# A change to a kernel

A Trainium2 kernel in raw Bass. Each change is traced through the code before it is run; then its result is given, and at the end why.

## The inputs

The reference program's inputs, by name, type and shape:

~~~text
x: float32 [32, 64, 288]
cond_1152: float32 [32, 288]
L0_cond_P: float32 [288, 64]
L0_cond_W: float32 [2016, 288]
L0_cond_b: float32 [2016]
L1_cond_W_qkv: float32 [288, 864]
L1_cond_b_qkv: float32 [864]
L1_cond_W_proj: float32 [288, 288]
L1_cond_b_proj: float32 [288]
L1_cond_W_fc1: float32 [288, 1152]
L1_cond_b_fc1: float32 [1152]
L1_cond_W_fc2: float32 [1152, 288]
L1_cond_b_fc2: float32 [288]
L1_cond_W_ada: float32 [288, 1728]
L1_cond_b_ada: float32 [1728]
~~~

## The kernel

This version passes the check below. Parts that the changes do not touch are left out, as marked.

~~~python
from contextlib import ExitStack
from math import factorial
import numpy as np
import concourse.bass as bass
from concourse import mybir
ALU = mybir.AluOpType
ACT = mybir.ActivationFunctionType
AX = mybir.AxisListType
F32 = mybir.dt.float32
B, L, C = 32, 64, 288
H, DH = 16, 18
D = 64
FF = 4 * C
KC, NK = 96, C // 96
NP = B // 2
G = 2
NG = NP // G
GT = G * 128
NF = FF // 128
HEADS = ((0, 6), (6, 11), (11, 16))
WHOLE, PAIRS = (slice(0, GT),), (slice(0, 128), slice(128, GT))
HP = 6 * DH
PIECES = ((0, 0, 6), (1, 6, 8), (1, 8, 11), (2, 11, 16))
VW = DH + 1
SQUARINGS = 9
TERMS = 5
LN_EPS = 1e-6
GELU_C = float(np.sqrt(2.0 / np.pi))
GELU_A = 0.044715
C_ID = 0
# ... lines 31 to 33 left out
C_NGT = C_M2 + 32
C_LE = C_NGT + 64
C_LV = C_LE + 64
C_LVT = C_LV + 6 * 64
C_HALF = C_LVT + 6 * 64
# ... lines 39 to 41 left out
C_ONES = C_N2I + 128
C_HM = C_ONES + B
NCONST = C_HM + 6
E_STAGES = 1 + (TERMS - 1) + 1 + SQUARINGS
E_FIRST = 16
E_OUTS = [4] + (TERMS - 2) * [1] + [3, 1] + (SQUARINGS - 1) * [3] + [1]
SKEW_AT = 5
ADA_AT = 11
FOLD_AT = 9
def E_BEFORE(j):
    return max(0, j - E_FIRST) * 4 * E_STAGES // (D - E_FIRST)
def E_ACT(stage, q):
    return 4 * sum(E_OUTS[:stage]) + (q + 1) * E_OUTS[stage]
# ... lines 55 to 72 left out
    for at, value in ((C_4I, 4), (C_2I, 2), (C_N2I, -2)):
# ... lines 74 to 78 left out
def cond_block_kernel(nc, x, xT, condT, PT_, Wfold, bfold, Wada, bada_col, bada_gate, Wq, Wk, bq, bk,
                      Wv, bv, Wp, bp, Wf1, bf1, Wf2, bf2, consts, scratch, gate_scratch, out):
    with ExitStack() as ctx:
        def sb(name, shape):
            return ctx.enter_context(nc.sbuf_tensor(name, shape, F32))
        def sem(name):
            return ctx.enter_context(nc.semaphore(name))
        ps = ctx.enter_context(nc.psum_tensor("ps", [128, 8, 512], F32))
        cst = sb("cst", [128, NCONST])
        xs = sb("xs", [128, NP, C])
        wq = sb("wq", [KC, NK, C])
        wk = sb("wk", [KC, NK, C])
# ... lines 91 to 97 left out
        bf1s = sb("bf1s", [128, NF])
        gate_a = sb("gate_a", [128, NP, C])
        adaT = sb("adaT", [KC, 4, NK, B])
        bac = sb("bac", [KC, 4, NK])
# ... lines 102 to 105 left out
        eT = sb("eT", [KC, NK, B])
        areaA = sb("areaA", [128, NK * NP * 128 + 768])
        xTs = areaA[0:KC, 0:NK * 2048].rearrange("p (k t) -> p k t", k=NK)
        hx = areaA[:, 0:NF * GT].rearrange("p (n t) -> p n t", n=NF)
# ... lines 110 to 118 left out
        bfs = areaC[0:1, NK * 2048:NK * 2048 + 2048]
        gate_m = areaC[:, 0:NP * C].rearrange("p (n c) -> p n c", n=NP)
        XY = areaC[:, NP * C:NP * C + 2048].rearrange("p (n s j) -> p n s j", n=NP, s=2)
        XD = areaB[:, 0:2048].rearrange("p (n b j) -> p n b j", n=NP, b=2)
        BD = areaB[:, 2048:4096].rearrange("p (n b j) -> p n b j", n=NP, b=2)
        areaD = sb("areaD", [128, 2048])
        Fm = areaD[:, 0:1024].rearrange("p (n j) -> p n j", n=NP)
        Am = areaD[:, 1024:2048].rearrange("p (n j) -> p n j", n=NP)
        Vb = areaD[:, 0:G * 8 * 4 * VW].rearrange("p (g n b v) -> p g n b v", g=G, n=8, b=2)
        oN = areaD[:, 1216:1216 + G * C].rearrange("p (g c) -> p g c", g=G)
        areaE = sb("areaE", [128, 2048])
        zT = areaE[:, 0:1024].rearrange("p (n t) -> p n t", n=NP)
        qT = areaE[0:HP, 0:3 * GT].rearrange("p (c t) -> p c t", c=3)
        kD = [a[0:HP].rearrange("p (r t) -> p r t", t=GT)
              for a in (areaC[:, NP * C:NP * C + 1536], areaC[:, NP * C + 1536:NP * C + 2816], areaE[:, 768:2048])]
        vB = areaD[:, 0:512]
        Ft = areaE[:, 0:1024].rearrange("p (n j) -> p n j", n=NP)
        cI = areaE[:, 1024:1664].rearrange("p (k s j) -> p k s j", k=TERMS, s=2)
        Zl = areaE[0:D, 1664:2048].rearrange("p (l j) -> p l j", l=6)
        AT = sb("AT", [D, C + 1])
# ... lines 139 to 141 left out
        TAU = sb("TAU", [D, D])
# ... lines 143 to 145 left out
        NB = sb("NB", [D, D])
        tauc = sb("tauc", [D, 1])
        Vn = sb("Vn", [KC, NK, D])
        Z = sb("Z", [D, 2, D])
        Ztl = sb("Ztl", [D, 6, D])
        X = sb("X", [D, 2, D])
        P = sb("P", [D, 2, D])
        tV = sb("tV", [D, D])
        Fq = sb("Fq", [D, 2, D])
        Us = sb("Us", [KC, NK, D])
        Ut = sb("Ut", [128, C])
        hT = sb("hT", [KC, NK, GT])
        xn = sb("xn", [128, G, C])
# ... lines 159 to 176 left out
        s_am, e_pe, e_act = sem("s_am"), sem("e_pe"), sem("e_act")
        s_z, s_zs, s_w, s_ws, s_xr, s_xrs = (sem(n) for n in ("s_z", "s_zs", "s_w", "s_ws", "s_xr", "s_xrs"))
        dch = sem("dch")
        a_st, a_rs, a_xn, a_T, a_mod, a_hT = (sem(n) for n in ("a_st", "a_rs", "a_xn", "a_T", "a_mod", "a_hT"))
        a_Q, a_q, a_K, a_k, a_V, a_v = (sem(n) for n in ("a_Q", "a_q", "a_K", "a_k", "a_V", "a_v"))
# ... lines 182 to 191 left out
        def _(sp):
# ... lines 193 to 223 left out
            for g, tile in enumerate((gate_a, gate_m)):
                rows = gate_scratch.rearrange("(n b) g c -> g b n c", b=2)[g]
                for b in range(2):
                    sp.dma_start(tile[64 * b:64 * b + 64], rows[b].unsqueeze(0).broadcast_to([L, NP, C])
                                 ).then_inc(ld_g, 16)
            with sp.Fori(0, NG - 1) as u:
# ... lines 230 to 236 left out
        def _(pool):
# ... lines 238 to 245 left out
            pool.wait_ge(ld_f, 64)
            m1 = cst[:, C_M1:C_M1 + 32].unsqueeze(1).broadcast_to([128, NP, 32])
            m2 = cst[:, C_M2:C_M2 + 32].unsqueeze(1).broadcast_to([128, NP, 32])
            t1, t2 = XY[:, :, 0, 0:32], XY[:, :, 1, 0:32]
            pool.tensor_tensor(t1, Fm[:, :, 0:32], m1, ALU.mult).then_inc(s_mk, 1)
# ... lines 251 to 266 left out
            for q in range(4):
                pool.wait_ge(e_act, E_ACT(E_STAGES - 1, q))
                for b in range(2):
                    at = slice(64 * b, 64 * b + 64)
                    pool.tensor_tensor(BD[at, 4 * q:4 * q + 4, b], XY[at, 4 * q:4 * q + 4, 0],
                                       XY[at, 4 * q:4 * q + 4, 1], ALU.add).then_inc(e_sum, 1)
                    pool.wait_ge(e_sum, 2 * q + b + 1)
# ... lines 274 to 281 left out
            def rstd(stat, done, n):
                pool.wait_ge(stat, n)
                pool.tensor_tensor(rs[:], ve[:], cst[:, C_HALF:C_HALF + G], ALU.pow).then_inc(done, 1)
            def shift(mod, done, n, which, g):
                pool.wait_ge(mod, n)
                pool.tensor_tensor(hT[:].rearrange("p k (b t) -> p k b t", b=4),
                                   hT[:].rearrange("p k (b t) -> p k b t", b=4),
                                   adaT[:, which, :, bass.ds(4 * g, 4)].unsqueeze(3).broadcast_to([KC, NK, 4, L]),
                                   ALU.add).then_inc(done, 1)
            def residual(yready, done, n, g, gate):
                pool.wait_ge(yready, n)
                pool.tensor_tensor(tp[:], tp[:], gate[:, bass.ds(G * g, G)], ALU.mult).then_inc(done, 1)
                pool.wait_ge(done, 2 * n)
                pool.tensor_tensor(xs[:, bass.ds(G * g, G)], xs[:, bass.ds(G * g, G)], tp[:], ALU.add).then_inc(done, 1)
# ... lines 296 to 299 left out
            def step(g, prev, nxt, nxt2):
                if nxt:
                    shift(a_mod, a_hT, g + 2, 0, g + 1)
                if nxt2:
                    rstd(a_st, a_rs, g + 3)
                if prev:
                    residual(a_y, a_res, g, g - 1, gate_a)
# ... lines 307 to 314 left out
            def mstep(u, prev, nxt, nxt2):
                if nxt:
                    shift(m_mod, m_hT, u + 2, 2, u + 1)
                if nxt2:
                    rstd(m_st, m_rs, u + 3)
                if prev:
                    residual(m_y, m_res, u, u - 1, gate_m)
                else:
                    residual(a_y, a_res, NG, NG - 1, gate_a)
# ... lines 324 to 335 left out
        def _(act):
            act.wait_ge(ld_c, 16)
            nc.scalar.activation(eT[:], cT[:], ACT.Exp, scale=-1.0).then_inc(s_exp, 1)
            def skew_out():
                act.wait_ge(s_vps, 1)
                nc.scalar.activation(vB, ps[:, 0, :], ACT.Copy, scale=1.0 / (1 << SQUARINGS)).then_inc(s_vsb, 1)
            def ada_out(a):
                if a == 0:
                    act.wait_ge(s_ada, 1)
                    act.wait_ge(s_b1, 2)
                for k in range(NK):
                    at = 32 * (NK * a + k)
                    nc.scalar.activation(adaT[:, a, k], ps[0:KC, 4, at:at + 32], ACT.Identity,
                                         bias=bac[:, a, k:k + 1]).then_inc(s_adas, 1)
            def gates_out():
                act.wait_ge(s_gps, 1)
                nc.scalar.activation(gates[:], ps[0:2 * B, 5, 0:C], ACT.Copy).then_inc(s_gsb, 1)
            def exp_out(stage, q):
# ... lines 354 to 356 left out
                def diagonal(tile, half):
                    for b in range(2):
                        at = slice(64 * b, 64 * b + 64)
                        nc.scalar.activation(tile[at, quarter, b], half[at], ACT.Copy,
                                             scale=2.0 if stage == TERMS - 1 else 1.0).then_inc(e_act, 1)
                if stage == 0:
                    src = ps[:, q, 0:4 * D].rearrange("p (n j) -> p n j", n=4)
                    for s in range(2):
                        coef = float((-1) ** TERMS / factorial(2 * TERMS + s))
                        nc.scalar.activation(XY[:, quarter, s], src, ACT.Copy, scale=coef).then_inc(e_act, 1)
                    diagonal(BD, src)
                elif stage == TERMS - 1:
                    nc.scalar.activation(XY[:, quarter], src, ACT.Copy, scale=2.0).then_inc(e_act, 1)
                    diagonal(XD, src[:, :, 0])
                elif stage == TERMS:
                    src = ps[:, q, 0:4 * D].rearrange("p (n j) -> p n j", n=4)
                    nc.scalar.activation(XY[:, quarter, 1], src, ACT.Copy, scale=-1.0).then_inc(e_act, 1)
                else:
                    nc.scalar.activation(XY[:, quarter], src, ACT.Copy).then_inc(e_act, 1)
                    if TERMS < stage < E_STAGES - 1:
                        diagonal(XD, src[:, :, 0])
            def skew_blocks(b):
                top, low = slice(64 * b, 64 * b + 32), slice(64 * b + 32, 64 * b + 64)
                nc.scalar.activation(Am[top, :, 32:64], Fm[top, :, 32:64], ACT.Copy).then_inc(s_ab, 1)
                nc.scalar.activation(Am[low, :, 0:32], Ft[low, :, 32:64], ACT.Copy, scale=-1.0).then_inc(s_ab, 1)
# ... lines 382 to 405 left out
            def q_out(n):
                act.wait_ge(a_Q, n)
                for c, (h0, h1) in enumerate(HEADS):
                    at = slice(0, DH * (h1 - h0))
                    nc.scalar.activation(qT[at, c], ps[at, 6 + c // 2, 256 * (c % 2):256 * (c % 2) + 256],
                                         ACT.Identity, bias=bqs[at, c:c + 1], scale=float(DH) ** -0.5).then_inc(a_q, 1)
            def ot_out(n):
                act.wait_ge(a_OT, n)
                for g in range(G):
                    nc.scalar.activation(oT[:, g].rearrange("p k t -> p (k t)"), ps[0:KC, 6 + g, 0:NK * 128],
                                         ACT.Copy).then_inc(a_ot, 1)
            def exps(n):
                for t in range(G):
                    act.wait_ge(a_sub, 4 * n - 2 + 2 * t)
                    nc.scalar.activation(Pm[:, t], Pm[:, t], ACT.Exp).then_inc(a_exp, 1)
            def pt_out(n):
                for i in range(4):
                    act.wait_ge(a_PT, 4 * n - 3 + i)
                    nc.scalar.activation(Pt[:, i // 2, i % 2].rearrange("p r m -> p (r m)"), ps[:, i, :],
                                         ACT.Copy).then_inc(a_pt, 1)
# ... lines 426 to 428 left out
            def step(g, prev, nxt):
                if prev:
                    ot_out(g)
                exps(g + 1)
                pt_out(g + 1)
                if nxt:
                    q_out(g + 2)
# ... lines 436 to 441 left out
            def mstep(u, prev, parts=WHOLE):
                if prev:
                    act.wait_ge(m_g, u)
                for j in range(5):
                    act.wait_ge(m_F, 5 * u + j + 1)
                    for c in range(2 * j, min(2 * j + 2, NF)):
                        ins = nc.scalar.activation(hs[:, c], ps[:, j % 4, 256 * (c % 2):256 * (c % 2) + 256],
                                                   ACT.Square, bias=bf1s[:, c:c + 1])
                    ins.then_inc(m_sq, 1)
                for part, tok in enumerate(parts):
                    act.wait_ge(m_in, 2 * u + 2 + 2 * part)
                    nc.scalar.activation(hs[:, :, tok], hs[:, :, tok], ACT.Tanh, scale=GELU_C).then_inc(m_th, 1)
# ... lines 454 to 458 left out
        def _(dve):
            v = nc.vector
            count = [0]
            def link(ins):
                count[0] += 1
                ins.then_inc(dch, 1)
                dve.wait_ge(dch, count[0])
# ... lines 466 to 470 left out
            def qr(ins):
                steps[0] += 1
                ins.then_inc(q_ch, 1)
                return steps[0]
            v.memset(TAU[:], 1.0).then_inc(q_ch, 1)
            v.memset(NB[:], 0.0).then_inc(q_ch, 1)
            v.memset(AT[:, C:C + 1], 1e-15).then_inc(q_up, 1)
            steps[0] = 2
            dve.wait_ge(ld_q, 32)
            dve.wait_ge(q_ch, 2)
            for j in range(D):
                rows = slice(0, D) if j < 32 else slice(32, D)
                src = slice(32 * (j // 32), 32 * (j // 32) + 32)
                spread = (0, 32) if j < 32 else (32,)
                a, tail = AT[rows], bc[rows]
                below = cst[rows, C_NGT + j:C_NGT + j + 1]
                tau = TAU[rows, j:j + 1]
                dve.wait_ge(q_up, j + 1)
                for at in spread:
                    n = qr(v.stream_shuffle(bc[at:at + 32, j:C], AT[src, j:C], [j % 32] * 32))
                dve.wait_ge(q_ch, n)
                qr(v.tensor_scalar(q_m[rows], tail[:, j:j + 1], 0.0, -0.5, ALU.is_ge, ALU.add))
                dots = qr(v.tensor_tensor_reduce(out=scr[rows, j:C], in0=a[:, j:C], in1=tail[:, j:C], scale=1.0, scalar=0.0,
                                                 op0=ALU.mult, op1=ALU.add, accum_out=q_G[rows]))
                dve.wait_ge(q_act, j + 1)
                for at in spread:
                    n = qr(v.stream_shuffle(q_nqb[at:at + 32], q_nq[src], [j % 32] * 32))
                dve.wait_ge(q_ch, dots)
                qr(v.tensor_tensor(q_aa[rows], tail[:, j:j + 1], q_m[rows], ALU.mult))
                n = qr(v.tensor_tensor(q_am[rows], a[:, j:j + 1], q_m[rows], ALU.mult))
                dve.wait_ge(q_ch, n)
                n = qr(v.scalar_tensor_tensor(out=tau, in0=q_aa[rows], scalar=q_nqb[rows, 1:2], in1=q_nqb[rows, 0:1],
                                              op0=ALU.mult, op1=ALU.add))
                qr(v.scalar_tensor_tensor(out=q_w[rows], in0=q_am[rows], scalar=q_nqb[rows, 1:2], in1=q_G[rows],
                                              op0=ALU.mult, op1=ALU.add))
                dve.wait_ge(q_ch, n)
                n = qr(v.reciprocal(tau, tau))
                qr(v.tensor_tensor(NB[rows, j:j + 1], q_m[rows], q_nqb[rows, 1:2], ALU.mult))
                if j < D - 1:
                    dve.wait_ge(q_ch, n)
                    n = qr(v.scalar_tensor_tensor(out=q_cf[rows], in0=q_w[rows], scalar=tau, in1=below,
                                                  op0=ALU.mult, op1=ALU.mult))
                    dve.wait_ge(q_ch, n)
                    v.scalar_tensor_tensor(out=a[:, j + 1:C], in0=tail[:, j + 1:C], scalar=q_cf[rows, 0:1],
                                           in1=a[:, j + 1:C], op0=ALU.mult, op1=ALU.add).then_inc(q_up, 1)
                if j == FOLD_AT:
                    dve.wait_ge(ld_f, 64)
                    v.transpose(Ft.rearrange("p n j -> p (n j)"), Fm.rearrange("p n j -> p (n j)")).then_inc(s_ft, 1)
            dve.wait_ge(ld_k, 48)
            dve.wait_ge(q_ch, steps[0])
            v.tensor_tensor(NB[:], NB[:], i64, ALU.mult).then_inc(q_fin, 1)
            v.tensor_tensor(AT[:, 0:D], AT[:, 0:D], cst[0:D, C_LE:C_LE + D], ALU.mult).then_inc(q_fin, 1)
            dve.wait_ge(q_fin, 2)
            v.tensor_tensor(AT[:, 0:D], AT[:, 0:D], NB[:], ALU.add).then_inc(q_fin, 1)
            dve.wait_ge(q_fin, 3)
            link(v.tensor_tensor_reduce(out=scr[:, 0:D], in0=TAU[:], in1=i64, scale=1.0, scalar=0.0, op0=ALU.mult,
                                        op1=ALU.add, accum_out=tauc[:]))
            dve.wait_ge(s_pe, 1)
            v.tensor_copy(Vn[:], ps[0:KC, 0, 0:NK * D].rearrange("p (k d) -> p k d", k=NK)).then_inc(s_dv, 1)
            link(v.tensor_scalar(tV[:], AT[:, 0:D], tauc[:, 0:1], None, ALU.mult))
            dve.wait_ge(s_pe, 2)
            link(v.tensor_scalar(Z[:, 0], ps[0:D, 1, 0:D], tauc[:, 0:1], None, ALU.mult))
            link(v.tensor_tensor(Z[:, 1], ps[0:D, 1, 0:D], TAU[:], ALU.mult))
            for s, masks in enumerate((C_LV, C_LVT)):
                v.tensor_tensor((Zl, Ztl)[s][:], Z[:, s].unsqueeze(1).broadcast_to([D, 6, D]),
                                cst[0:D, masks:masks + 384].rearrange("p (l j) -> p l j", l=6), ALU.mult).then_inc(s_dv, 1)
            dve.wait_ge(s_dv, 3)
            v.tensor_tensor(X[:, 0], i64, Zl[:, 0], ALU.subtract).then_inc(s_dv, 1)
            v.tensor_tensor(X[:, 1], i64, Ztl[:, 0], ALU.subtract).then_inc(s_dv, 1)
            for level in range(1, 6):
                dve.wait_ge(s_pe, 2 * level + 1)
                v.tensor_copy(P[:], ps[0:D, 0, 0:2 * D].rearrange("p (s d) -> p s d", s=2)).then_inc(s_dv, 1)
                dve.wait_ge(s_pe, 2 * level + 2)
                v.tensor_tensor(X[:], X[:], ps[0:D, 1, 0:2 * D].rearrange("p (s d) -> p s d", s=2),
                                ALU.subtract).then_inc(s_dv, 1)
            dve.wait_ge(s_pe, 13)
            v.tensor_copy(Fq[:], ps[0:D, 2, 0:D].unsqueeze(1).broadcast_to([D, 2, D])).then_inc(s_dv, 1)
            dve.wait_ge(s_pe, 14)
            v.tensor_tensor(Us[:, 0], cst[0:KC, C_ID:C_ID + D], ps[0:KC, 3, 0:D], ALU.subtract).then_inc(s_dv, 1)
            v.tensor_scalar(Us[:, 1:3], ps[0:KC, 3, D:3 * D].rearrange("p (k d) -> p k d", k=2), -1.0, None,
                            ALU.mult).then_inc(s_dv, 1)
            v.tensor_scalar(Ut[:], ps[:, 4, 0:C], -1.0, None, ALU.mult).then_inc(s_dv, 1)
            dve.wait_ge(s_dv, 19)
            v.tensor_tensor(Ut[:, 0:D], Ut[:, 0:D], cst[:, C_ID2:C_ID2 + D], ALU.add).then_inc(s_dv, 1)
            for h in range(2):
                dve.wait_ge(s_z, h + 1)
                v.tensor_copy(zT[:, 8 * h:8 * h + 8], ps[:, 4 + h, :].rearrange("p (n t) -> p n t", n=8)).then_inc(s_zs, 1)
            for h in range(2):
                dve.wait_ge(s_w, h + 1)
                for b in range(2):
                    at = slice(64 * b, 64 * b + 64)
                    v.tensor_scalar(XD[at, 8 * h:8 * h + 8, b], ps[at, 6 + h, :].rearrange("p (n t) -> p n t", n=8),
                                    0.5, None, ALU.mult).then_inc(s_ws, 1)
            dve.wait_ge(ld_x, 16)
            def rotated(n):
                dve.wait_ge(s_xr, n + 1)
                v.tensor_tensor(xs[:, n], xs[:, n], ps[:, n % 4, 0:C], ALU.add).then_inc(s_xrs, 1)
            dve.wait_ge(ld_w, 16 * 8)
            v.tensor_scalar(bqs[:], bqs[:], float(DH) ** -0.5, None, ALU.mult).then_inc(s_bq, 1)
            def stats(stat, rstd, xnd, n, g):
                for t in range(G):
                    v.bn_stats(st[:, t], xs[:, bass.ds(G * g + t, 1)].rearrange("p a c -> p (a c)")).then_inc(stat[1], 1)
                dve.wait_ge(stat[1], 5 * n - 3)
                v.memset(held[:], 0.0).then_inc(stat[1], 1)
                for t in range(G):
                    v.bn_aggr(mv[:, t], st[:, t]).then_inc(stat[1], 1)
                dve.wait_ge(stat[1], 5 * n)
                v.tensor_scalar(ve[:], mv[:, :, 1], LN_EPS, None, ALU.add).then_inc(stat[0], 1)
                dve.wait_ge(rstd, n)
                for t in range(G):
                    v.tensor_scalar(xn[:, t], xs[:, bass.ds(G * g + t, 1)].rearrange("p a c -> p (a c)"),
                                    mv[:, t, 0:1], rs[:, t:t + 1], ALU.subtract, ALU.mult).then_inc(xnd, 1)
            def scale(T, mod, n, which, g, bank):
                dve.wait_ge(T, n)
                src = ps[0:KC, bank:bank + 2, :].rearrange("p b n -> p (b n)")[:, 0:NK * GT].rearrange(
                    "p (k b t) -> p k b t", k=NK, b=4)
                v.tensor_tensor(hT[:].rearrange("p k (b t) -> p k b t", b=4), src,
                                adaT[:, which, :, bass.ds(4 * g, 4)].unsqueeze(3).broadcast_to([KC, NK, 4, L]),
                                ALU.mult).then_inc(mod, 1)
            def k_out(n, chunks):
                for c in chunks:
                    dve.wait_ge(a_K, n)
                    heads = HEADS[c][1] - HEADS[c][0]
                    at = slice(0, DH * heads)
                    shape = [DH * heads, heads, GT]
                    src = ps[at, 4 + c // 2, 256 * (c % 2):256 * (c % 2) + 256]
                    v.scalar_tensor_tensor(out=kD[c][at], in0=src.unsqueeze(1).broadcast_to(shape), scalar=bks[at, c:c + 1],
                                           in1=cst[at, C_HM:C_HM + heads].unsqueeze(2).broadcast_to(shape),
                                           op0=ALU.add, op1=ALU.mult).then_inc(a_k, 1)
            def v_out(n):
                dve.wait_ge(a_V, n)
                for g in range(G):
                    for h in range(2):
                        at = slice(64 * h, 64 * h + 64)
                        v.tensor_tensor(
                            Vb[at, g].rearrange("p n b (h v) -> p n b h v", v=VW)[:, :, :, h, 0:DH],
                            ps[at, 4 + g, 0:C].rearrange("p (b n d) -> p n b d", b=2, n=8),
                            bvs[at].rearrange("p (n d) -> p n d", n=8).unsqueeze(2).broadcast_to([64, 8, 2, DH]),
                            ALU.add).then_inc(a_v, 1)
            def maxima(n):
                dve.wait_ge(a_S, n)
                v.tensor_reduce(mx[:].rearrange("p (e r) -> p e r", e=4), ps[:, 0:4, :].rearrange("p e (r m) -> p e r m", m=L),
                                AX.X, ALU.max).then_inc(a_mx, 1)
                dve.wait_ge(a_mx, n)
                for e in range(4):
                    v.tensor_tensor(Pm[:, e // 2, 512 * (e % 2):512 * (e % 2) + 512].rearrange("p (r m) -> p r m", m=L),
                                    ps[:, e, :].rearrange("p (r m) -> p r m", m=L),
                                    mx[:, 8 * e:8 * e + 8].unsqueeze(2).broadcast_to([128, 8, L]),
                                    ALU.subtract).then_inc(a_sub, 1)
            def norm(n):
                for g in range(G):
                    dve.wait_ge(a_PV, 2 * n - 1 + g)
                    for b in range(2):
                        at = slice(64 * b, 64 * b + 64)
                        src = ps[at, 4 + 2 * g:6 + 2 * g, 0:304].rearrange("p q (r b h v) -> p q r b h v", r=4, b=2, h=2)
                        for q in range(2):
                            v.reciprocal(rden[at, 2 * g + q], src[:, q, :, b, :, DH]).then_inc(a_rd, 1)
                    dve.wait_ge(a_rd, 8 * n - 4 + 4 * g)
                    for b in range(2):
                        at = slice(64 * b, 64 * b + 64)
                        for q in range(2):
                            src = ps[at, 4 + 2 * g + q, 0:304].rearrange("p (r b h v) -> p r b h v", r=4, b=2, h=2)
                            v.tensor_tensor(
                                oN[at, g, 144 * q:144 * q + 144].rearrange("p (r h d) -> p r h d", r=4, h=2),
                                src[:, :, b, :, 0:DH], rden[at, 2 * g + q].unsqueeze(3).broadcast_to([64, 4, 2, DH]),
                                ALU.mult).then_inc(a_o, 1)
            def proj_out(Y, y, res, n, bank, bias, half):
                dve.wait_ge(res, 2 * n - 1)
                dve.wait_ge(Y, G * n)
                if half is None:
                    v.tensor_tensor(tp[:], ps[:, bank:bank + 2, 0:C], bias[:].unsqueeze(1).broadcast_to([128, G, C]),
                                    ALU.add).then_inc(y, 1)
                else:
                    v.scalar_tensor_tensor(out=tp[:], in0=ps[:, bank:bank + 2, 0:C], scalar=half,
                                           in1=bias[:].unsqueeze(1).broadcast_to([128, G, C]),
                                           op0=ALU.mult, op1=ALU.add).then_inc(y, 1)
            v.memset(tp[:, 0, 0:1], 0.0).then_inc(a_res, 1)
            v.memset(tp[:, 1, 0:1], 0.0).then_inc(m_res, 1)
            A_ST = (a_st, sem("a_bn"))
            for n in range(G):
                rotated(n)
            dve.wait_ge(s_xrs, G)
            stats(A_ST, a_rs, a_xn, 1, 0)
            for n in range(G, NP):
                rotated(n)
            scale(a_T, a_mod, 1, 1, 0, 6)
            dve.wait_ge(s_xrs, NP)
            stats(A_ST, a_rs, a_xn, 2, 1)
            dve.wait_ge(s_vz, 3)
            k_out(1, (0, 1, 2))
            v_out(1)
            M_ST = (m_st, sem("m_bn"))
            def step(g, prev, nxt, nxt2):
                if nxt:
                    dve.wait_ge(a_V, g + 1)
                    scale(a_T, a_mod, g + 2, 1, g + 1, 6)
                else:
                    stats(M_ST, m_rs, m_xn, 1, 0)
                if nxt2:
                    stats(A_ST, a_rs, a_xn, g + 3, g + 2)
                maxima(g + 1)
                if nxt:
                    k_out(g + 2, (0,))
                if prev:
                    proj_out(a_Y, a_y, a_res, g, 6, bps, None)
                if nxt:
                    k_out(g + 2, (1, 2))
                norm(g + 1)
                if nxt:
                    v_out(g + 2)
            step(0, False, True, True)
            with dve.Fori(1, NG - 2) as g:
                step(g, True, True, True)
            step(NG - 2, True, True, False)
            step(NG - 1, True, False, False)
            dve.wait_ge(ld_m, 16 * 4)
            dve.wait_ge(a_V, NG)
            scale(m_T, m_mod, 1, 3, 0, 4)
            stats(M_ST, m_rs, m_xn, 2, 1)
            def mstep(u, prev, nxt, nxt2, parts=WHOLE):
                for j in range(5):
                    dve.wait_ge(m_sq, 5 * u + j + 1)
                    for c in range(2 * j, min(2 * j + 2, NF)):
                        ins = v.tensor_scalar(hx[:, c], ps[:, j % 4, 256 * (c % 2):256 * (c % 2) + 256],
                                              bf1s[:, c:c + 1], None, ALU.add)
                        ins.then_inc(m_hx, 1)
                if nxt:
                    scale(m_T, m_mod, u + 2, 3, u + 1, 4)
                for part, tok in enumerate(parts):
                    v.tensor_scalar(hs[:, :, tok], hs[:, :, tok], GELU_A, 1.0, ALU.mult, ALU.add).then_inc(m_in, 1)
                    dve.wait_ge(m_in, 2 * u + 1 + 2 * part)
                    if part == 0:
                        dve.wait_ge(m_hx, 9 * u + 9)
                    v.tensor_tensor(hs[:, :, tok], hs[:, :, tok], hx[:, :, tok], ALU.mult).then_inc(m_in, 1)
                if nxt2:
                    stats(M_ST, m_rs, m_xn, u + 3, u + 2)
                if prev:
                    proj_out(m_Y, m_y, m_res, u, 6, bf2s, 0.5)
                else:
                    proj_out(a_Y, a_y, a_res, NG, 6, bps, None)
                for part, tok in enumerate(parts):
                    dve.wait_ge(m_th, u + 1 + part)
                    v.scalar_tensor_tensor(out=hg[:, :, tok], in0=hs[:, :, tok], scalar=1.0, in1=hx[:, :, tok],
                                           op0=ALU.add, op1=ALU.mult).then_inc(m_g, 1)
            mstep(0, False, True, True)
            dve.wait_ge(a_res, 2 * NG + 1)
            with dve.Fori(1, NG - 2) as u:
                mstep(u, True, True, True)
            mstep(NG - 2, True, True, False)
            mstep(NG - 1, True, False, False, PAIRS)
            dve.wait_ge(m_res, 2 * NG - 1)
            for t in range(G):
                dve.wait_ge(m_Y, G * NG - 1 + t)
                v.scalar_tensor_tensor(out=tp[:, t], in0=ps[:, 6 + t, 0:C], scalar=0.5, in1=bf2s[:],
                                       op0=ALU.mult, op1=ALU.add).then_inc(m_y, 1)
        @block.tensor
        def _(pe):
            def mm(out_, lhsT, rhs, first=True, last=True):
                return nc.tensor.matmul(out_, lhsT, rhs, start=first, stop=last)
            ones = cst[0:1, C_ONES:C_ONES + B]
            pe.wait_ge(ld_k, 48)
            pe.wait_ge(ld_q, 32)
            pe.wait_ge(s_silu, 1)
            pe.wait_ge(ld_v, 48)
            for k in range(NK + 1):
                for n in range(4):
                    lhsT, rhs = (sT[:, k], wfold[:, k, 512 * n:512 * n + 512]) if k < NK else (
                        ones, bfs[:, 512 * n:512 * n + 512])
                    ins = mm(ps[B * n:B * n + B, 0, :], lhsT, rhs, k == 0, k == NK)
            ins.then_inc(s_vps, 1)
            pe.wait_ge(ld_ada, 48)
            for a, part in enumerate((0, 1, 3, 4)):
                for c in range(NK):
                    for k in range(NK):
                        col = part * C + c * KC
                        ins = mm(ps[0:KC, 4, 32 * (NK * a + c):32 * (NK * a + c) + 32], wada[:, k, col:col + KC],
                                 sT[:, k], k == 0, k == NK - 1)
            ins.then_inc(s_ada, 1)
            for k in range(NK + 1):
                for n, part in enumerate((2, 5)):
                    lhsT, rhs = (sT[:, k], wada[:, k, part * C:part * C + C]) if k < NK else (ones, bag[:, n])
                    ins = mm(ps[B * n:B * n + B, 5, 0:C], lhsT, rhs, k == 0, k == NK)
            ins.then_inc(s_gps, 1)
            def product(left, right, width, q, added):
                for lhs, rhs, out_ in added:
                    nc.tensor.matmul(out_, lhs, rhs, start=rhs is added[0][1], stop=False, skip_group_check=True)
                for n in range(4):
                    for b in range(2):
                        at = slice(64 * b, 64 * b + 64)
                        lhsT, rhs = (left[at, 4 * q + n], right[at, 4 * q + n]) if left is Am else (
                            left[:, 4 * q + n, b], right[:, 4 * q + n].rearrange("p s j -> p (s j)"))
                        ins = nc.tensor.matmul(ps[at, q, width * n:width * n + width], lhsT, rhs,
                                               start=not added and n == 0, stop=True, skip_group_check=True)
                ins.then_inc(e_pe, 1)
            pe.wait_ge(s_am, 4)
            pe.wait_ge(s_ab, 4)
            pe.wait_ge(s_vsb, 1)
            for stage in range(E_STAGES):
                for q in range(4):
                    bank = ps[:, q, :].rearrange("p (n s j) -> p n s j", n=4, s=2)
                    mine = slice(4 * q, 4 * q + 4)
                    if stage == 0:
                        product(Am, Am, D, q, [])
                        continue
                    if stage == 1:
                        pe.wait_ge(e_h, q + 1)
                        pe.wait_ge(e_act, E_ACT(0, q))
                    else:
                        pe.wait_ge(e_act, E_ACT(stage - 1, q))
                    if stage < TERMS:
                        k = TERMS - 1 - stage
                        added = [] if k == 0 else [
                            (ident, cI[:, k].unsqueeze(1).broadcast_to([128, 4, 2, D]), bank)]
                        product(BD, XY, 2 * D, q, added)
                    elif stage == TERMS:
                        product(Am, XY[:, :, 1], D, q,
                                [(cst[:, C_N2I:C_N2I + 128], Am[:, mine], ps[:, q, 0:4 * D].rearrange("p (n j) -> p n j", n=4))])
                    else:
                        product(XD, XY, 2 * D, q,
                                [(cst[:, C_4I:C_4I + 128], XY[:, mine, 0], bank[:, :, 0]),
                                 (cst[:, C_2I:C_2I + 128], XY[:, mine, 1], bank[:, :, 1])])
            pe.wait_ge(q_fin, 3)
            pe.wait_ge(s_adas, 4 * NK)
            pe.wait_ge(s_gsb, 1)
            pe.wait_ge(e_act, E_ACT(E_STAGES - 1, 3))
            for k in range(NK):
                ins = nc.tensor.transpose(ps[0:KC, 0, D * k:D * k + D], AT[:, KC * k:KC * k + KC], i64)
            ins.then_inc(s_pe, 1)
            pe.wait_ge(s_dv, 1)
            for k in range(NK):
                ins = mm(ps[0:D, 1, 0:D], Vn[:, k], Vn[:, k], k == 0, k == NK - 1)
            ins.then_inc(s_pe, 1)
            for level in range(1, 6):
                pe.wait_ge(s_dv, 5 + 2 * (level - 1))
                mm(ps[0:D, 0, 0:D], Ztl[:, level], X[:, 0])
                mm(ps[0:D, 0, D:2 * D], Zl[:, level], X[:, 1]).then_inc(s_pe, 1)
                pe.wait_ge(s_dv, 6 + 2 * (level - 1))
                mm(ps[0:D, 1, 0:D], X[:, 1], P[:, 0])
                mm(ps[0:D, 1, D:2 * D], X[:, 0], P[:, 1]).then_inc(s_pe, 1)
            pe.wait_ge(s_dv, 15)
            mm(ps[0:D, 2, 0:D], X[:, 1], tV[:]).then_inc(s_pe, 1)
            pe.wait_ge(s_dv, 16)
            for k in range(NK):
                mm(ps[0:KC, 3, D * k:D * k + D], AT[:, KC * k:KC * k + KC], Fq[:, 0])
            mm(ps[:, 4, 0:C], Fq[:].rearrange("p a b -> p (a b)"), AT[:, 0:C]).then_inc(s_pe, 1)
            pe.wait_ge(s_dv, 20)
            pe.wait_ge(ld_xt, 16)
            for h in range(2):
                for k in range(NK):
                    for b in range(2):
                        rhs = xTs[:, k].rearrange("p (n b t) -> p b n t", b=2, t=L)[:, b, 8 * h:8 * h + 8]
                        ins = mm(ps[64 * b:64 * b + 64, 4 + h, :], Us[:, k], rhs, k == 0, k == NK - 1)
                ins.then_inc(s_z, 1)
            pe.wait_ge(e_sum, 8)
            for h in range(2):
                pe.wait_ge(s_zs, h + 1)
                for n in range(8 * h, 8 * h + 8):
                    for b in range(2):
                        at = slice(64 * b, 64 * b + 64)
                        ins = mm(ps[at, 6 + h, L * (n % 8):L * (n % 8) + L], BD[:, n, b], zT[:, n])
                ins.then_inc(s_w, 1)
            for n in range(NP):
                pe.wait_ge(s_ws, 2 * (n // 8) + 2)
                if n >= 4:
                    pe.wait_ge(s_xrs, n - 3)
                mm(ps[:, n % 4, 0:C], XD[:, n].rearrange("p b t -> p (b t)"), Ut[:]).then_inc(s_xr, 1)
            def turn(xnd, T, n, bank):
                pe.wait_ge(xnd, G * n)
                flat = ps[0:KC, bank:bank + 2, :].rearrange("p b n -> p (b n)")
                for k in range(NK):
                    for t in range(G):
                        ins = nc.tensor.transpose(flat[:, GT * k + 128 * t:GT * k + 128 * t + 128],
                                                  xn[:, t, KC * k:KC * k + KC], ident)
                ins.then_inc(T, 1)
            def qk(w, bank, ready, n):
                for c, (h0, h1) in enumerate(HEADS):
                    for k in range(NK):
                        ins = mm(ps[0:DH * (h1 - h0), bank + c // 2, 256 * (c % 2):256 * (c % 2) + 256],
                                 w[:, k, DH * h0:DH * h1], hT[:, k], k == 0, k == NK - 1)
                ins.then_inc(ready, 1)
            def values(n):
                for t in range(G):
                    for b in range(2):
                        tok = slice(128 * t + 64 * b, 128 * t + 64 * b + 64)
                        for k in range(NK):
                            for h in range(2):
                                ins = mm(ps[64 * h:64 * h + 64, 4 + t, 144 * b:144 * b + 144], hT[:, k, tok],
                                         wv[:, k, 144 * h:144 * h + 144], k == 0, k == NK - 1)
                ins.then_inc(a_V, 1)
            def scores(n):
                pe.wait_ge(a_q, 3 * n)
                pe.wait_ge(a_k, 3 * n)
                for t in range(G):
                    for c, h0, h1 in PIECES:
                        first, rows = HEADS[c][0], slice(0, DH * (HEADS[c][1] - HEADS[c][0]))
                        for b in range(2):
                            tok = slice(128 * t + 64 * b, 128 * t + 64 * b + 64)
                            ins = mm(ps[64 * b:64 * b + 64, 2 * t + h0 // 8, L * (h0 % 8):L * (h0 % 8) + L * (h1 - h0)],
                                     qT[rows, c, tok],
                                     kD[c][rows, h0 - first:h1 - first, tok])
                ins.then_inc(a_S, 1)
            def turn_out(n):
                pe.wait_ge(a_o, 8 * n)
                for g in range(G):
                    for k in range(NK):
                        ins = nc.tensor.transpose(ps[0:KC, 6 + g, 128 * k:128 * k + 128],
                                                  oN[:, g, KC * k:KC * k + KC], ident)
                ins.then_inc(a_OT, 1)
            def project(n):
                pe.wait_ge(a_ot, 2 * n)
                for t in range(G):
                    for k in range(NK):
                        ins = mm(ps[:, 6 + t, 0:C], oT[:, t, k], wp[:, k], k == 0, k == NK - 1)
                    ins.then_inc(a_Y, 1)
            def turn_p(n):
                for t in range(G):
                    pe.wait_ge(a_exp, 2 * n - 1 + t)
                    for q in range(2):
                        for r in range(4):
                            ins = nc.tensor.transpose(ps[:, 2 * t + q, 128 * r:128 * r + 128],
                                                      Pm[:, t, 512 * q + 128 * r:512 * q + 128 * r + 128], ident)
                        ins.then_inc(a_PT, 1)
            def pv(n, g):
                pe.wait_ge(a_pt, 4 * n - 2 + 2 * g)
                if g == 0:
                    pe.wait_ge(a_v, 4 * n)
                for q in range(2):
                    for r in range(4):
                        ins = mm(ps[:, 4 + 2 * g + q, 4 * VW * r:4 * VW * r + 4 * VW], Pt[:, g, q, r],
                                 Vb[:, g, 4 * q + r].rearrange("p b v -> p (b v)"))
                ins.then_inc(a_PV, 1)
            pe.wait_ge(s_vz, 3)
            pe.wait_ge(ld_w, 16 * 8)
            turn(a_xn, a_T, 1, 6)
            pe.wait_ge(a_hT, 1)
            qk(wk, 4, a_K, 1)
            qk(wq, 6, a_Q, 1)
            pe.wait_ge(a_k, 3)
            values(1)
            pe.wait_ge(a_q, 3)
            turn(a_xn, a_T, 2, 6)
            def step(g, prev, nxt, nxt2):
                scores(g + 1)
                if prev:
                    if nxt:
                        pe.wait_ge(a_mod, g + 2)
                    turn_out(g)
                if nxt:
                    pe.wait_ge(a_v, 4 * (g + 1))
                    pe.wait_ge(a_hT, g + 2)
                    qk(wk, 4, a_K, g + 2)
                if prev:
                    project(g)
                turn_p(g + 1)
                if prev:
                    pe.wait_ge(a_y, g)
                if nxt:
                    qk(wq, 6, a_Q, g + 2)
                    pe.wait_ge(a_k, 3 * (g + 2))
                pv(g + 1, 0)
                if nxt:
                    pe.wait_ge(a_q, 3 * (g + 2))
                pv(g + 1, 1)
                pe.wait_ge(a_o, 8 * g + 4)
                if nxt:
                    values(g + 2)
                if nxt2:
                    pe.wait_ge(a_o, 8 * g + 8)
                    turn(a_xn, a_T, g + 3, 6)
            step(0, False, True, True)
            with pe.Fori(1, NG - 2) as g:
                step(g, True, True, True)
            step(NG - 2, True, True, False)
            step(NG - 1, True, False, False)
            turn(m_xn, m_T, 1, 4)
            turn_out(NG)
            def hidden(u):
                pe.wait_ge(m_hT, u + 1)
                for j in range(5):
                    if j == 4:
                        pe.wait_ge(m_hx, 9 * u + 2)
                    for c in range(2 * j, min(2 * j + 2, NF)):
                        for k in range(NK):
                            ins = mm(ps[:, j % 4, 256 * (c % 2):256 * (c % 2) + 256],
                                     wf1[:, k, 128 * c:128 * c + 128], hT[:, k], k == 0, k == NK - 1)
                    ins.then_inc(m_F, 1)
            def down(n, by_pair=False):
                pe.wait_ge(m_g, n)
                for t in range(G):
                    if by_pair and t == 1:
                        pe.wait_ge(m_g, n + 1)
                    for c in range(NF):
                        ins = mm(ps[:, 6 + t, 0:C], hg[:, c, 128 * t:128 * t + 128], wf2[:, c], c == 0, c == NF - 1)
                    ins.then_inc(m_Y, 1)
            pe.wait_ge(ld_m, 16 * 4)
            def mstep(u, prev, nxt):
                if prev:
                    pe.wait_ge(m_hx, 9 * u)
                hidden(u)
                if nxt:
                    turn(m_xn, m_T, u + 2, 4)
                if prev:
                    down(u)
                else:
                    project(NG)
            mstep(0, False, True)
            with pe.Fori(1, NG - 1) as u:
                mstep(u, True, True)
            mstep(NG - 1, True, False)
            down(NG, by_pair=True)
def kernel(x, cond_1152, L0_cond_P, L0_cond_W, L0_cond_b, L1_cond_W_qkv, L1_cond_b_qkv, L1_cond_W_proj,
           L1_cond_b_proj, L1_cond_W_fc1, L1_cond_b_fc1, L1_cond_W_fc2, L1_cond_b_fc2, L1_cond_W_ada, L1_cond_b_ada):
    import concourse.bacc as bacc
    from concourse.bass_utils import run_bass_kernel_spmd
    def chunks(a):
        return a.reshape(NK, KC, -1).transpose(1, 0, 2)
    def rep(a, n):
        return np.tile(np.asarray(a)[None], (n,) + (1,) * np.asarray(a).ndim)
    def parities(a):
        return a.reshape(-1, 8, 2, DH).transpose(0, 2, 1, 3).reshape(-1, C)
    def head_rows(a):
        rows = np.zeros((HP, 3), np.float32)
        for c, (h0, h1) in enumerate(HEADS):
            rows[:DH * (h1 - h0), c] = a[DH * h0:DH * h1]
        return rows
    tokens = np.asarray(x).reshape(B * L, C)
    Wr, br = np.asarray(L0_cond_W), np.asarray(L0_cond_b)
    packed = np.zeros((D, D), np.int64)
# ... lines 999 to 1034 left out
    for name, a in arrays.items():
        a = np.ascontiguousarray(a)
        feed[f"in_{name}"] = a
        args.append(nc.dram_tensor(f"in_{name}", a.shape, F32, kind="ExternalInput").ap())
    args.append(nc.dram_tensor("skew_scratch", (B, 2048), F32, kind="Internal").ap())
    args.append(nc.dram_tensor("gate_scratch", (B, 2, C), F32, kind="Internal").ap())
    args.append(nc.dram_tensor("out", (B * L, C), F32, kind="ExternalOutput").ap())
# ... lines 1042 to 1045 left out
~~~

## The check

Each version is built for the chip and then run in the instruction-level simulator with its race detector on. The run must end, and the outputs must be finite and agree with the reference within bounds. A version can fail by a data race, a semaphore race, a deadlock, NaN or inf, wrong values, a read of memory that it has not written, or a refusal by the build. The simulator fills memory that was never written with NaN and refuses most reads of bytes that still belong to an earlier tile.

## Change 1, to the kernel above

~~~diff
--- before.py
+++ after.py
@@ -555,12 +555,14 @@
             for h in range(2):
                 dve.wait_ge(s_z, h + 1)
                 v.tensor_copy(zT[:, 8 * h:8 * h + 8], ps[:, 4 + h, :].rearrange("p (n t) -> p n t", n=8)).then_inc(s_zs, 1)
-            for h in range(2):
+            def w_out(h):
                 dve.wait_ge(s_w, h + 1)
                 for b in range(2):
                     at = slice(64 * b, 64 * b + 64)
-                    v.tensor_scalar(XD[at, 8 * h:8 * h + 8, b], ps[at, 6 + h, :].rearrange("p (n t) -> p n t", n=8),
+                    v.tensor_scalar(XD[at, 8 * h:8 * h + 8, b],
+                                    ps[at, (6, 4)[h], :].rearrange("p (n t) -> p n t", n=8),
                                     0.5, None, ALU.mult).then_inc(s_ws, 1)
+            w_out(0)
             dve.wait_ge(ld_x, 16)
             def rotated(n):
                 dve.wait_ge(s_xr, n + 1)
@@ -651,13 +653,17 @@
                 rotated(n)
             dve.wait_ge(s_xrs, G)
             stats(A_ST, a_rs, a_xn, 1, 0)
-            for n in range(G, NP):
+            for n in range(G, NP // 2):
                 rotated(n)
             scale(a_T, a_mod, 1, 1, 0, 6)
-            dve.wait_ge(s_xrs, NP)
+            w_out(1)
+            dve.wait_ge(s_xrs, NP // 2)
             stats(A_ST, a_rs, a_xn, 2, 1)
             dve.wait_ge(s_vz, 3)
             k_out(1, (0, 1, 2))
+            for n in range(NP // 2, NP):
+                rotated(n)
+            dve.wait_ge(s_xrs, NP)
             v_out(1)
             M_ST = (m_st, sem("m_bn"))
             def step(g, prev, nxt, nxt2):
@@ -822,18 +828,21 @@
                         ins = mm(ps[64 * b:64 * b + 64, 4 + h, :], Us[:, k], rhs, k == 0, k == NK - 1)
                 ins.then_inc(s_z, 1)
             pe.wait_ge(e_sum, 8)
-            for h in range(2):
+            def turned(h):
                 pe.wait_ge(s_zs, h + 1)
                 for n in range(8 * h, 8 * h + 8):
                     for b in range(2):
                         at = slice(64 * b, 64 * b + 64)
-                        ins = mm(ps[at, 6 + h, L * (n % 8):L * (n % 8) + L], BD[:, n, b], zT[:, n])
+                        ins = mm(ps[at, (6, 4)[h], L * (n % 8):L * (n % 8) + L], BD[:, n, b], zT[:, n])
                 ins.then_inc(s_w, 1)
-            for n in range(NP):
-                pe.wait_ge(s_ws, 2 * (n // 8) + 2)
-                if n >= 4:
-                    pe.wait_ge(s_xrs, n - 3)
-                mm(ps[:, n % 4, 0:C], XD[:, n].rearrange("p b t -> p (b t)"), Ut[:]).then_inc(s_xr, 1)
+            def back(h):
+                pe.wait_ge(s_ws, 2 * h + 2)
+                for n in range(8 * h, 8 * h + 8):
+                    if n >= 4:
+                        pe.wait_ge(s_xrs, n - 3)
+                    mm(ps[:, n % 4, 0:C], XD[:, n].rearrange("p b t -> p (b t)"), Ut[:]).then_inc(s_xr, 1)
+            turned(0)
+            back(0)
             def turn(xnd, T, n, bank):
                 pe.wait_ge(xnd, G * n)
                 flat = ps[0:KC, bank:bank + 2, :].rearrange("p b n -> p (b n)")
@@ -902,13 +911,17 @@
             pe.wait_ge(s_vz, 3)
             pe.wait_ge(ld_w, 16 * 8)
             turn(a_xn, a_T, 1, 6)
+            turned(1)
+            pe.wait_ge(s_ws, 4)
             pe.wait_ge(a_hT, 1)
             qk(wk, 4, a_K, 1)
             qk(wq, 6, a_Q, 1)
+            back(1)
             pe.wait_ge(a_k, 3)
             values(1)
             pe.wait_ge(a_q, 3)
             turn(a_xn, a_T, 2, 6)
+            pe.wait_ge(s_xrs, NP)
             def step(g, prev, nxt, nxt2):
                 scores(g + 1)
                 if prev:
~~~

### Trace

1. Hunks in order.
   - DVE: the `for h` loop over `s_w` becomes `w_out(h)`, reading bank `(6, 4)[h]` instead of `6 + h`. Only `w_out(0)` stays in place.
   - DVE: the rotation loop that starts at `G` now stops at `NP // 2` = 8. `w_out(1)` comes after `scale(a_T, ...)`, the wait before the second `stats` is `s_xrs` >= 8, and tiles 8..15 rotate after `k_out(1, ...)`, followed by a wait for 16.
   - PE: `turned(h)` and `back(h)` replace two loops; only half 0 runs at the old place.
   - PE: `turned(1)` and a wait `s_ws` >= 4 come after `turn(..., 1, 6)`, `back(1)` comes after `qk(wq, 6, ...)`, and a wait `s_xrs` >= 16 precedes `step(0)`.

2. Is bank 4 free when `turned(1)` writes it? Its earlier contents are z half 0, copied by DVE into `zT[:, 0:8]` with `s_zs` 1. `turned(1)` waits `s_zs` >= 2, so both copies are done. The older `Ut` read of bank 4 precedes `dve.wait_ge(s_dv, 19)`. The bank is free.

3. Is bank 4 drained before K lands there? `qk(wk, 4, a_K, 1)` writes banks 4 and 5. PE first executes `pe.wait_ge(s_ws, 4)`. `s_ws` counts two per `w_out`, all from DVE, so 4 means both reads of the second half are complete.

4. Banks 6 and 7. `turn(..., 1, 6)` writes 768 columns across 6 and 7. Bank 6 held half 0, read by `w_out(0)`; `back(0)` waited `s_ws` >= 2 before that. Bank 7 no longer carries w. `qk(wq, 6, ...)` needs DVE's `scale` read finished: `a_hT` >= 1 follows Pool's `shift`, which waits `a_mod`, which `scale` increments. During `turned(1)` PE is on bank 4 while DVE reads 6 and 7 or banks 0..3, so no bank is shared.

5. Banks 0..3 in `back`. For n = 4, `s_xrs` >= 1: `rotated(0)` has read bank 0. For n = 8, `s_xrs` >= 5: `rotated(4)` has read bank 0. For n = 12, `s_xrs` >= 9: `rotated(8)`. For n = 15, 12: `rotated(11)` freed bank 3. `scores(1)` next writes banks 0..3. Its own waits, `a_q` 3 and `a_k` 3, no longer imply the last rotations, because `k_out` now precedes `rotated(8)`. The added `pe.wait_ge(s_xrs, NP)` closes exactly that gap.

6. Do PE and DVE wait on each other in a circle?
   - PE: half 0, `turn` (needs `a_xn` 2), `turned(1)`, `s_ws` 4, `a_hT` 1, K, Q, `back(1)`, `a_k` 3, V, `a_q` 3, `turn` 2 (`a_xn` 4), `s_xrs` 16.
   - DVE: `w_out(0)`, rotate 0..1, `stats` 1 (gives `a_xn` 2), rotate 2..7 (all from `back(0)`), `scale` (needs `a_T` 1), `w_out(1)` (needs `s_w` 2), `s_xrs` 8, `stats` 2, `k_out` (needs `a_K` 1), rotate 8..15, `v_out(1)` (needs `a_V` 1).
   - `back(0)` for n = 4..7 waits `s_xrs` 1..4. Counts 3 and 4 come from `rotated(2)` and `rotated(3)`, which follow `stats` 1. That `stats` needs only Pool's `rstd` 1, not PE's `turn`. No circle.
   - `back(1)` at n = 12 needs `rotated(8)`, reached after `k_out`, whose `a_K` was issued before `back(1)`. `stats` 2 needs `a_rs` 2 from Pool. Even if Pool performs `rstd` 2 before `shift` 1, `stats` 2 depends on `turned(1)`, which PE issues before its `a_hT` wait. No circle.

7. Does anything still gated behind the old order block the new one? PE now passes `s_vz` >= 3 and `ld_w` >= 128 before `turned(1)` and `back(1)`. If Pool or SP produced these only after `s_w` 2, `s_xr` 16 or `s_xrs` 16, the kernel would stall. Those lines are left out. `Vb` lies in areaD, whereas BD and XD lie in areaB and zT in areaE, so the visible layout gives the zeroing no need for the moved work. DVE already passed `ld_w` >= 128 before `stats` 1. Nothing printed forms a cycle.

8. Are zT and BD intact for the delayed `turned(1)`? `zT[:, 8:16]` occupies areaE columns 512..1023. `qT` covers 0..767 and `kD[2]` covers 768..2047. ACT writes `qT` only after `a_Q` 1, and DVE writes `kD[2]` only after `a_K` 1. Both increments sit on later PE matmuls. The Trainium skill's TensorE page states that matmuls start and complete in program order, so the zT reads are over by then. BD sits in areaB 2048..4095; later tenants are in left-out lines, and no printed writer touches it between `e_sum` 8 and `turned(1)`.

9. XD halves. `w_out(1)` writes `XD[:, 8:16]` diagonal blocks while `back(0)` may have read 0..7: disjoint. `back(1)` waits `s_ws` >= 4 first. The off-diagonal blocks are as before. If Pm or Pt shares areaB, `maxima(1)` comes after DVE's wait for `s_xrs` 16, and each rotation waited for its `s_xr`; XD has been read.

10. `xs` and `xn`. `stats` 2 reads tiles 2 and 3, covered by `s_xrs` 8. It rewrites `xn` after `scale` waited `a_T` 1, so the first transpose is done. `stats` 3 reads tiles 4 and 5 in `step(0)`; DVE has waited `s_xrs` 16 by then. Pool's first residual waits `a_y`, a DVE increment later than that wait, so rotated tiles are visible to it.

11. V stage. `values(1)` writes banks 4 and 5 after `a_k` 3, so K has been read. `v_out(1)` now follows the rotations, but PE does not reuse banks 4 and 5 for the next K until `a_v` 4. `turn` 2 writes banks 6 and 7 after `a_q` 3. Both remain closed.

12. Legality and counts. `w_out` has one PSUM input and an SBUF output, the same form as before. `turned(1)` writes one full bank in 64-column blocks, each block a single matmul group, so cleared bits harm no open accumulation. `s_w` ends at 2, `s_ws` 4, `s_xr` 16 and `s_xrs` 16; each has one incrementing engine and monotone waits. Names `turned`, `back` and `w_out` are defined before use.

13. Weighing: the riskiest new accesses are the `scores(1)` writes to banks 0..3 against late rotations, closed by `pe.wait_ge(s_xrs, NP)`, and K into bank 4, closed by `pe.wait_ge(s_ws, 4)`. No printed fault remains. The residual risk is a left-out gate behind `ld_w` or `s_vz`, or a left-out tenant of areaB. The forecast is a pass.

Verdict before the run: it passes the check (chance of passing: 86 in 100).

### Result

The version passed the check.

## Why change 1 passed

A near version failed with a data race:

~~~text
PsumBankConflict: PSUM bank conflict (core 0): PE WRITE(ps) and the earlier DVE READ(ps) both use PSUM bank 0, partitions 0-31, and nothing orders them: the earlier instruction is DVE instruction #971 and engine PE is only synchronized with DVE instructions through #970.
Prior Instruction I-2452 : DVE TensorTensor wait:S[s_xr]>=13 out=[dt.float32@xs_set+3456:[[4608, 128], [1, 288]]] in=[dt.float32@xs_set+3456:[[4608, 128], [1, 288]], dt.float32@ps_set:[[4096, 128], [1, 288]]] op=AluOpType.add  update:S[s_xrs]++1
[cut]
~~~

From that version to this one:

~~~diff
--- before.py
+++ after.py
@@ -922,4 +922,5 @@
             pe.wait_ge(a_q, 3)
             turn(a_xn, a_T, 2, 6)
+            pe.wait_ge(s_xrs, NP)
             def step(g, prev, nxt, nxt2):
                 scores(g + 1)
~~~

The weakest place is `scores(1)`, which writes PSUM banks 0 to 3. In the kernel before change 1, DVE executed `dve.wait_ge(s_xrs, NP)` before `k_out(1, (0, 1, 2))`, so PE's `pe.wait_ge(a_k, 3 * n)` also covered all 16 rotations. Change 1 puts `rotated(8)` to `rotated(15)` after `k_out`, and `a_k` no longer covers them. PE's strongest remaining wait is in `back(1)`: at n = 15 it is `s_xrs` >= 12, which ends at `rotated(11)`. The last four rotations read banks 0 to 3 unordered. The added `pe.wait_ge(s_xrs, NP)` orders all four before `step(0)`.

The near version lacks only that line. Its message names a DVE read waiting `S[s_xr]>=13`, which is `rotated(12)` on bank 12 % 4 = 0, and says PE is synchronized one DVE instruction short (#970 against #971). That matches `rotated(11)`. The PE writer is not named; it is likely the first matmul of `scores(1)`.

The rule is in the message and in the Trainium skill's PSUM page: two engines on one bank and quadrant must be ordered, and the hardware does not arbitrate, so without the line a chip could get `PSUM_COLLISION` (not run).

The trace in hindsight. The forecast was right. Step 5 decided it: it saw that "`k_out` now precedes `rotated(8)`", so `a_q` 3 and `a_k` 3 stop covering the last rotations, and it named the added wait as what closes the gap. Its counts (1, 5, 9 and 12 for n = 4, 8, 12 and 15) agree with `s_xrs` >= n - 3. Step 7 (`s_vz`, `ld_w`) and parts of steps 8 and 9 (later tenants of areaB) rested on left-out lines. The pass settles for the simulated run that those gates do not block and that no conflict was found there; it does not settle a chip run.

To carry over. When work on one engine is moved past an instruction whose semaphore another engine waits on, check which PSUM reads that semaphore used to cover, and whether a direct wait now covers the last ones before the banks are written again.
